# Deeper source-index prefetch and relocated gather guards in both edge sweeps

A Trainium2 kernel in raw Bass, reviewed for correctness before it was run.

## The reference

~~~python
import numpy as np
import jax
import jax.numpy as jnp
def _softmax(x, axis=-1):
    return jax.nn.softmax(x, axis=axis)
def _gelu(x):
    return jax.nn.gelu(x, approximate=True)
def _silu(x):
    return jax.nn.silu(x)
def _sigmoid(x):
    return jax.nn.sigmoid(x)
def _layernorm(x, axis=-1, eps=1e-05):
    m = jnp.mean(x, axis=axis, keepdims=True)
    v = jnp.var(x, axis=axis, keepdims=True)
    return (x - m) / jnp.sqrt(v + eps)
def _scatter_add(tgt, idx, src, axis=0):
    return tgt.at[idx].add(src)
def _segment_sum(src, seg, n):
    return jax.ops.segment_sum(src, seg, n)
kernel_name = 'mk_gnn_resnorm_d2_gnn_r8_2a0757'
def setup_inputs(seed: int=0):
    np.random.seed(seed)
    _w = jnp.asarray
    def _rec_inputs():
        import jax
        import jax.numpy as jnp
        _gk = jax.random.key(seed)
        x = -0.000202 + 1 * jax.random.normal(jax.random.fold_in(_gk, 1), (12500, 128), jnp.float32)
        src = jax.random.randint(jax.random.fold_in(_gk, 2), (200000,), 0, 12500, jnp.int32)
        dst = jax.random.randint(jax.random.fold_in(_gk, 3), (200000,), 0, 12500, jnp.int32)
        _o = jnp.argsort(dst, stable=True)
        src = src[_o]
        dst = dst[_o]
        edge_attr_128 = -4.21973e-05 + 0.999841 * jax.random.normal(jax.random.fold_in(_gk, 12), (200000, 128), jnp.float32)
        return (x, src, dst, edge_attr_128)
    x, src, dst, edge_attr_128 = _rec_inputs()
    def _L0_gnn_setup():
        import jax, jax.numpy as jnp
        import numpy as np
        N_NODES = 6250
        N_EDGES = 100000
        IN_DIM = 128
        HEADS = 4
        C = 32
        HID = HEADS * C
        NEG_SLOPE = 0.2
        LN_EPS = 1e-05
        key = jax.random.key(seed)
        ks = jax.random.split(key, 6)
        x = jax.random.normal(ks[0], (N_NODES, IN_DIM), dtype=jnp.float32)
        edge_index = jax.random.randint(ks[1], (2, N_EDGES), 0, N_NODES, dtype=jnp.int64)
        scale = 1.0 / np.sqrt(IN_DIM)
        W_l = jax.random.normal(ks[2], (IN_DIM, HID), dtype=jnp.float32) * scale
        W_r = jax.random.normal(ks[3], (IN_DIM, HID), dtype=jnp.float32) * scale
        att = jax.random.normal(ks[4], (HEADS, C), dtype=jnp.float32) * (1.0 / np.sqrt(C))
        bias = jnp.zeros((HID,), dtype=jnp.float32)
        ln_gamma = jnp.ones((HID,), dtype=jnp.float32)
        ln_beta = jnp.zeros((HID,), dtype=jnp.float32)
        return {'x': x, 'edge_index': edge_index, 'W_l': W_l, 'W_r': W_r, 'att': att, 'bias': bias, 'ln_gamma': ln_gamma, 'ln_beta': ln_beta}
    _L0_gnn_all = _L0_gnn_setup()
    _L0_gnn_in = {k: v for k, v in _L0_gnn_all.items() if k in ('W_l', 'W_r', 'att', 'bias', 'ln_gamma', 'ln_beta')}
    del _L0_gnn_all
    def _L1_gnn_setup():
        import jax, jax.numpy as jnp
        import numpy as np
        N_NODES = 12500
        N_EDGES = 75000
        D = 128
        key = jax.random.key(seed)
        ks = jax.random.split(key, 6)
        node_feat = jax.random.normal(ks[0], (N_NODES, D), dtype=jnp.float32)
        edge_feat = jax.random.normal(ks[1], (N_EDGES, D), dtype=jnp.float32)
        src = jax.random.randint(ks[2], (N_EDGES,), 0, N_NODES, dtype=jnp.int32)
        dst = jax.random.randint(ks[3], (N_EDGES,), 0, N_NODES, dtype=jnp.int32)
        lim = 1.0 / np.sqrt(D)
        W1 = jax.random.uniform(ks[4], (D, D), jnp.float32, -lim, lim)
        b1 = jnp.zeros((D,), jnp.float32)
        W2 = jax.random.uniform(ks[5], (D, D), jnp.float32, -lim, lim)
        b2 = jnp.zeros((D,), jnp.float32)
        return {'node_feat': node_feat, 'edge_feat': edge_feat, 'src': src, 'dst': dst, 'W1': W1, 'b1': b1, 'W2': W2, 'b2': b2}
    _L1_gnn_all = _L1_gnn_setup()
    _L1_gnn_in = {k: v for k, v in _L1_gnn_all.items() if k in ('W1', 'b1', 'W2', 'b2')}
    del _L1_gnn_all
    return {'x': x, 'src': src, 'dst': dst, 'edge_attr_128': edge_attr_128, 'L0_gnn_W_l': _L0_gnn_in['W_l'], 'L0_gnn_W_r': _L0_gnn_in['W_r'], 'L0_gnn_att': _L0_gnn_in['att'], 'L0_gnn_bias': _L0_gnn_in['bias'], 'L0_gnn_ln_gamma': _L0_gnn_in['ln_gamma'], 'L0_gnn_ln_beta': _L0_gnn_in['ln_beta'], 'L1_gnn_W1': _L1_gnn_in['W1'], 'L1_gnn_b1': _L1_gnn_in['b1'], 'L1_gnn_W2': _L1_gnn_in['W2'], 'L1_gnn_b2': _L1_gnn_in['b2']}
def reference(x, src, dst, edge_attr_128, L0_gnn_W_l, L0_gnn_W_r, L0_gnn_att, L0_gnn_bias, L0_gnn_ln_gamma, L0_gnn_ln_beta, L1_gnn_W1, L1_gnn_b1, L1_gnn_W2, L1_gnn_b2):
    import jax
    import jax.numpy as jnp
    def _L0_gnn_ref(x, edge_index, W_l, W_r, att, bias, ln_gamma, ln_beta):
        import jax, jax.numpy as jnp
        import numpy as np
        N_NODES = 6250
        N_EDGES = 100000
        IN_DIM = 128
        HEADS = 4
        C = 32
        HID = HEADS * C
        NEG_SLOPE = 0.2
        LN_EPS = 1e-05
        N = x.shape[0]
        loops = jnp.arange(N, dtype=edge_index.dtype)
        ei = jnp.concatenate([edge_index, jnp.stack([loops, loops])], axis=1)
        src, dst = (ei[0], ei[1])
        xl = (x @ W_l).reshape(N, HEADS, C)
        xr = (x @ W_r).reshape(N, HEADS, C)
        h = xl[src] + xr[dst]
        e = jnp.einsum('ehc,hc->eh', jax.nn.leaky_relu(h, NEG_SLOPE), att)
        emax = jax.ops.segment_max(e, dst, num_segments=N)
        emax = jnp.where(jnp.isfinite(emax), emax, 0.0)
        p = jnp.exp(e - emax[dst])
        denom = jax.ops.segment_sum(p, dst, num_segments=N)
        alpha = p / denom[dst]
        msg = alpha[:, :, None] * xl[src]
        out = jax.ops.segment_sum(msg, dst, num_segments=N).reshape(N, HID) + bias
        out = out + x
        mean = jnp.mean(out, axis=-1, keepdims=True)
        var = jnp.var(out, axis=-1, keepdims=True)
        return (out - mean) * jax.lax.rsqrt(var + LN_EPS) * ln_gamma + ln_beta
    def _L1_gnn_ref(node_feat, edge_feat, src, dst, W1, b1, W2, b2):
        import jax, jax.numpy as jnp
        import numpy as np
        N_NODES = 12500
        N_EDGES = 75000
        D = 128
        m = node_feat[src] + edge_feat
        neigh = jax.ops.segment_sum(m, dst, num_segments=node_feat.shape[0])
        h = 2.0 * node_feat + neigh
        h = h @ W1 + b1
        h = jnp.where(h > 0, h, 0.01 * h)
        return h @ W2 + b2
    edge_index = jnp.stack([src, dst])
    x = _layernorm(x + _L0_gnn_ref(x, edge_index, L0_gnn_W_l, L0_gnn_W_r, L0_gnn_att, L0_gnn_bias, L0_gnn_ln_gamma, L0_gnn_ln_beta), axis=-1)
    x = _layernorm(x + _L1_gnn_ref(x, edge_attr_128, src, dst, L1_gnn_W1, L1_gnn_b1, L1_gnn_W2, L1_gnn_b2), axis=-1)
    return x
_drawn_inputs = setup_inputs
def setup_inputs(seed=0):
    import zlib
    import numpy as np
    out = dict(_drawn_inputs(seed))
    spreads = {'L0_gnn_bias': (0.0, 0.1),
     'L0_gnn_ln_gamma': (1.0, 0.2),
     'L0_gnn_ln_beta': (0.0, 0.1),
     'L1_gnn_b1': (0.0, 0.326),
     'L1_gnn_b2': (0.0, 0.1)}
    factors = {}
    for name, (base, spread) in spreads.items():
        noise = np.random.default_rng([zlib.crc32(name.encode()), seed]).standard_normal(out[name].shape)
        drawn = base * np.exp(spread * noise) if base else spread * noise
        out[name] = jnp.asarray(drawn.astype(out[name].dtype))
    for name, factor in factors.items():
        out[name] = (out[name] * factor).astype(out[name].dtype)
    return out
~~~

## The kernel before

This version passed the check below.

Parts that the change does not touch are left out, as marked.

~~~python
from contextlib import ExitStack
import concourse.bass as bass
from concourse import mybir
F32 = mybir.dt.float32
I32 = mybir.dt.int32
ALU = mybir.AluOpType
ACT = mybir.ActivationFunctionType
AX = mybir.AxisListType
P = 128
D = 128
H = 4
C = D // H
T = 8
G = P * T
U = 4
UP = 10
R = 5
HC = C + 1
WC = H * HC + H
NA = 48
DW = D + H
BIG = 2.0 ** 112
GAT_SLOPE, MLP_SLOPE, EPS = 0.2, 0.01, 1e-5
SOFT_LINKS = 5
EXTRA = 0
LAST = 2
REAL = 12500
SPAN = 2 * P
LAG = 1
BACK = 3
AHEAD = 1
class Group:
    def __init__(self, j, c, u=U):
        self.j, self.c, self.u = j, c, u
    def __add__(self, n):
        return Group(self.j, self.c + n, self.u)
    def times(self, a, b=0):
        return a * self.c + b if self.j is None else self.j * (self.u * a) + (a * self.c + b)
    def use(self, a, b, ring=U):
        at = a * (self.c // ring) + b
        return at if self.j is None else self.j * (a * (self.u // ring)) + at
    def at_least(self, n):
        return self.j is not None or self.c >= n
def node_loop(eng, pairs, stages):
    def steps(j, numbers):
        for c in numbers:
            for stage, lag in stages:
                if j is not None or 0 <= c - lag < pairs:
                    stage(Group(j, c - lag, UP))
    steps(None, range(UP))
    with eng.Fori(0, pairs // UP - 1) as j:
        steps(j, range(UP, 2 * UP))
    steps(None, range(pairs, pairs + max(lag for _, lag in stages)))
def sweep(eng, groups, step, ends=None, layer=0, back=1):
    def part(tag, j, first, steps, lo, n):
        regs = []
        if ends is not None:
            regs = [eng.alloc_register(f"ends{layer}_{tag}_{k}") for k in range(2 * n)]
            eng.load(regs, ends[0:1, bass.ds(2 * first if j is None else j * (2 * U), 2 * n)])
        for c in steps:
            step(Group(j, c), lambda g: (regs[2 * (g.c - lo)], regs[2 * (g.c - lo) + 1]))
    part("head", None, 0, range(back), 0, max(2, back))
    with eng.Fori(0, groups // U - 1) as j:
        part("body", j, 0, range(back, U + back), 0, U + max(2, back))
    base = groups - U
    part("tail", None, base, range(base + back, groups + back), base, U)
def walk(eng, tag, groups, step, back, extra=0, wants=()):
    loops = (groups - back) // U
    pool = []
    def part(j, steps, last):
        held, used = [], 0
        for table, width, lag, limit in wants:
            lo, hi = max(steps[0] - lag, 0), min(last - lag, limit)
            n = max(hi - lo, 0) * width
            while len(pool) < used + n:
                pool.append(eng.alloc_register(f"{tag}_{len(pool)}"))
            regs, used = pool[used:used + n], used + n
            if n:
                eng.load(regs, table[0:1, bass.ds(lo * width if j is None else j * (U * width) + lo * width, n)])
            held.append((lo, width, regs))
        def near(k, g):
# ... lines 82 to 108 left out
def build(nc, a, out, edges, groups, blocks):
    nodes, real = blocks * P, REAL
    pairs = blocks // 2
    assert groups % U == 0 and groups > U and pairs % UP == 0 and pairs > UP
    assert nodes - 2 * UP * P <= real <= nodes - SPAN
    assert edges % T == 0 and 0 < groups * G - edges < G
    ctx = ExitStack()
    with ctx:
        def sb(name, shape, dt=F32):
            return ctx.enter_context(nc.sbuf_tensor(name, shape, dt))
        def pb(name, shape):
            return ctx.enter_context(nc.psum_tensor(name, shape, F32))
        xl_table = nc.dram_tensor("xl_table", (nodes, DW), F32, kind="Internal").ap()
        xr_table = nc.dram_tensor("xr_table", (nodes + P, D), F32, kind="Internal").ap()
        sums_table = nc.dram_tensor("sums_table", (nodes + P, WC), F32, kind="Internal").ap()
        e_table = nc.dram_tensor("e_table", (nodes, H), F32, kind="Internal").ap()
        x1_table = nc.dram_tensor("x1_table", (nodes, D), F32, kind="Internal").ap()
# ... lines 126 to 152 left out
        e_self = sb("e_self", [P, blocks, H])
        src_idx = [sb(f"src_idx{s}", [P, T], I32) for s in range(U)]
        rows = [sb(f"rows{s}", [P, T, DW]) for s in range(U)]
        dst_near = [sb(f"dst_near{s}", [P, T + 2], I32) for s in range(U)]
# ... lines 157 to 193 left out
        pool_waits, pe_waits, v_waits, sp_waits, act_waits = (
            nc.alloc_semaphore(n) for n in ("pool_waits", "pe_waits", "v_waits", "sp_waits", "act_waits"))
        sems = {}
        def S(name):
            if name not in sems:
                sems[name] = nc.alloc_semaphore(name)
# ... lines 200 to 238 left out
        with nc.Block() as block:
            @block.sync
            def _(sp):
# ... lines 242 to 245 left out
                def load(q):
                    if q.c % 2:
                        return
                    if q.at_least(2 * R):
                        sp.wait_ge(S("x_taken"), q.times(1, 2 - 2 * R))
                    s = q.c // 2 % R
# ... lines 252 to 260 left out
                node_loop(sp, pairs, [(load, 0), (store, 7)])
                for g in range(AHEAD):
                    sp.dma_start(src_idx[g][:, :], bass.AP(a["src"].tensor, g * G, [[T, P], [1, T]]))\
                      .then_inc(S(f"src_in0{g}"), 16)
                sp.wait_ge(S("xr_out"), 8 * pairs)
                for s in range(R):
                    sp.wait_ge(S(f"xl_out{s}"), 16 * (pairs // (2 * R)))
            @block.gpsimd
            def _(pool):
                pool.memset(ident[:, :], 0.0).then_inc(S("ident0"), 1)
                pool.wait_ge(S("ident0"), 1)
                pool.affine_select(out=ident[:, :], in_=ident[:, :], compare_op=ALU.not_equal, fill=1.0,
                                   base=0, pattern=[[-1, P]], channel_multiplier=1).then_inc(S("ident_ready"), 1)
                pool.iota(iota_i[:, :], pattern=[[1, P]], base=0, channel_multiplier=0).then_inc(S("iota_ready"), 1)
                pool.iota(ids_i[:, :], pattern=[[P, blocks]], base=0, channel_multiplier=1)\
                    .then_inc(S("iota_ready"), 1)
                def add_linear(q):
                    pool.wait_ge(S("self_summed"), q.times(1, 1))
                    e_of = e_self_pair[:, q.times(1)]
                    pool.tensor_tensor(e_of, e_of, ring_w[q.c % (2 * R)][:, :, D:DW], ALU.add).then_inc(S("e_made"), 1)
                node_loop(pool, pairs, [(add_linear, 0)])
            @block.tensor
            def _(pe):
                pe.wait_ge(S("ident_ready"), 1)
                def across(q):
                    pe.wait_ge(S(f"x_in{q.c // 2 % R}"), q.use(16, 16, 2 * R))
                    if q.at_least(2):
                        pe.wait_ge(S("xT_ready"), q.times(1, -1))
                    for b in range(2):
# ... lines 290 to 292 left out
                def product(q):
                    pe.wait_ge(S("xT_ready"), q.times(1, 1))
                    if not q.at_least(1):
                        pe.wait_ge(S("products_in"), 32)
                        pe.wait_ge(S("linear_ready"), 1)
                    if q.at_least(2):
                        pe.wait_ge(S("xr_ready"), q.times(1, -1))
                        pe.wait_ge(S("self_added"), q.times(1, -1))
# ... lines 301 to 308 left out
            def _(act):
# ... lines 310 to 331 left out
                def copy_out(q):
                    s = q.c % (2 * R)
                    act.wait_ge(S("lr_ready"), q.times(1, 1))
                    if q.at_least(2 * R):
                        act.wait_ge(S(f"xl_out{s // 2}"), q.use(16, 0, 2 * R))
                        act.wait_ge(S("e_made"), q.times(1, 1 - 2 * R))
                    act.activation(ring_w[s], lr_bank[q.c % 2][:, :, 0:DW], ACT.Copy).then_inc(S("xl_ready"), 1)
# ... lines 339 to 350 left out
            def _(v):
# ... lines 352 to 426 left out
                v.tensor_copy(firsts[:, :], firsts_bank)
        end_phase(*[f"src_in0{g}" for g in range(AHEAD)])
        SET = 1864
        room = sums[:, :, :].rearrange("p b k -> p (b k)")
# ... lines 431 to 442 left out
        sum_bank = [flat_h[1][:, 0:2 * D], flat_h[1][:, 0:2 * D], flat_h[0][:, 0:2 * D], pT1[:, 0:2 * D]]
        out_of_bank = [flat_h[1][:, 512:512 + 2 * D], flat_h[1][:, 512:512 + 2 * D], flat_h[0][:, 512:512 + 2 * D], pT2[:, 0:2 * D]]
        def at_rows(table, eng, start, width):
            at = eng.snap(start, min_val=0, max_val=nodes - SPAN)
            return bass.AP(table.tensor, at * width, [[2 * width, P], [1, 2 * width]])
        def load_rows(eng, start, k, landed):
            for at, table, width in ((at_x, a["x"], D), (at_xl, xl_table, DW), (at_pair + 2 * H, e_table, H)):
                eng.dma_start(piece(k, at, 2 * width), at_rows(table, eng, start, width)).then_inc(S(landed), 16)
        def stats_at(k0, k1):
            return msets[:, k0:k1, at_stat:at_stat + 24].rearrange("p f (b s) -> p f b s", b=2)
        def merge_phase(g):
            return 0 if not g.at_least(1) else (g.c - 1) % U + 1
        def merge_of(g):
            return Group(g.j, (g.c - 1) // U, 1)
        final = Group(None, groups // U, 1)
        neigh_t = xr[:, :, :].rearrange("p b d -> p (b d)")
        clear = -(-((blocks + 1) * P) // (groups // U))
        def left_over(eng, tag, body, left, size):
            span = [eng.alloc_register(f"{tag}_start"), eng.alloc_register(f"{tag}_count")]
            n, n16 = eng.alloc_register(f"{tag}_n"), eng.alloc_register(f"{tag}_n16")
            eng.load(span, left)
            eng.reg_mov(n16, 16)
            def one_window():
                body(span[0], lambda: eng.snap(n, min_val=1, max_val=1 << 20), lambda: eng.snap(n16, min_val=1, max_val=1 << 20))
                eng.reg_add(span[0], span[0], size)
                eng.reg_add(n16, n16, 16)
            further_windows(eng, n, span, one_window)
        def load_group(sp, g):
            s = g.c % U
            sp.wait_ge(S("dst_taken0"), g.times(1, 1))
            sp.dma_start(dst_near[s][:, :], bass.AP(a["dst"].tensor, g.times(G), [[T, P], [1, T + 2]]))\
              .then_inc(S(f"near_in0{s}"), 16)
            sp.dma_start(dst_row[s][:, 0:G + 2], bass.AP(a["dst"].tensor, g.times(G), [[0, P], [1, G + 2]]))\
              .then_inc(S(f"row_in0{s}"), 16)
        def load_sources(sp, g):
            s = g.c % U
            sp.wait_ge(S(f"rows_free0{s}"), g.use(1, 1))
            sp.dma_start(src_idx[s][:, :], bass.AP(a["src"].tensor, g.times(G), [[T, P], [1, T]]))\
              .then_inc(S(f"src_in0{s}"), 16)
        with nc.Block() as block:
            @block.sync
            def _(sp):
                base, n, n_more, home = (sp.alloc_register(r) for r in ("sp_base", "sp_n", "sp_n_more", "sp_home"))
                sp.reg_mov(n_more, 0)
                def window(first):
                    rows_at = sp.snap(first, min_val=0, max_val=nodes - 1)
                    return bass.AP(xr_table.tensor, rows_at * D, [[D, P], [1, D]])
                def step(g, near):
                    if g.j is None and g.c >= groups:
                        return
                    if merge_phase(g) == 3:
                        m = merge_of(g)
                        sp.load([home], homes[0:1, bass.ds(m.times(1), 1)])
                        wait_alone(sp, sp_waits, S("e_out"), 16)
                        wait_alone(sp, sp_waits, S("m_residual"), m.times(1, 1))
                        load_rows(sp, home, 0, "m_rows_in")
                    s = g.c % U
                    load_group(sp, g)
                    span = near(g)
                    sp.dma_start(xr_win[s][:, :], window(span[0])).then_inc(S(f"xr_in{s}"), 16)
                    sp.reg_mov(base, span[0])
                    def further():
                        sp.reg_add(base, base, P)
                        sp.reg_add(n_more, n_more, 1)
                        wait_alone(sp, sp_waits, S("xr_more_used"), sp.snap(n_more, min_val=1, max_val=1 << 20))
                        sp.dma_start(xr_more[:, :], window(base)).then_inc(S("xr_more_in"), 16)
                    further_windows(sp, n, span, further)
                    if not (g.j is None and g.c + AHEAD >= groups):
                        load_sources(sp, g + AHEAD)
                sweep(sp, groups, step, spans)
                last_homes = [sp.alloc_register(f"sp_home{k}") for k in range(LAST)]
                sp.load(last_homes, homes[0:1, spots - LAST:spots])
                for k in range(LAST):
                    load_rows(sp, last_homes[k], 1 + k, "last_rows_in")
                for s in range(BACK):
                    sp.wait_ge(S(f"rows_free0{s}"), groups // U + 1)
                    sp.dma_start(src_idx[s][:, :], bass.AP(a["src"].tensor, s * G, [[T, P], [1, T]]))\
                      .then_inc(S(f"src_in1{s}"), 16)
            @block.gpsimd
            def _(pool):
                with pool.Fori(0, groups // U) as j:
                    for s in range(U):
                        wait_alone(pool, pool_waits, S(f"src_in0{s}"), j * 16 + 16)
                        for t in range(T):
                            pool.indirect_dma_start(rows[s][:, t, :], None, xl_table[:, :],
                                                    bass.IndirectOffsetOnAxis(ap=src_idx[s][:, t:t + 1], axis=0))\
                                .then_inc(S(f"gathered0{s}"), 16)
            @block.tensor
            def _(pe):
                n, n_hide, n_in, n_sum, n_win = (pe.alloc_register(r) for r in
                                                 ("pe_n", "pe_n_hide", "pe_n_in", "pe_n_sum", "pe_n_win"))
                for r in (n_hide, n_in, n_sum, n_win):
                    pe.reg_mov(r, 0)
                count = lambda r: pe.snap(r, min_val=1, max_val=1 << 20)
                pe.sem_inc(S("xr_more_used"), 1)
                pe.sem_inc(S("node_more_used"), 1)
                pe.sem_inc(S("edge_more_used"), 1)
                pe.sem_inc(S("m_residual"), 1)
                def sources(g):
                    s, h = g.c % U, ph[0]
                    wait_alone(pe, pe_waits, S(f"gathered0{s}"), g.use(16 * T, 16 * T))
                    if g.at_least(1):
                        pe.wait_ge(S("relu_ready"), g.times(2, 0))
                    for t in range(T):
                        pe.matmul(h[:, t, :], rows[s][:, t, 0:D], ident[:, :], start=(t % 4 == 0), stop=False,
                                  is_transpose=True)
                def targets(g, span):
                    s, h = g.c % U, ph[0]
                    def product(xr_of, one_hot, stop):
                        by_tile = one_hot.rearrange("n (t p) -> n t p", t=T)
                        return [pe.matmul(h[:, k:k + 4, :], xr_of[:, :], by_tile[:, k:k + 4, :], start=False, stop=stop)
                                for k in range(0, T, 4)]
                    def further():
                        pe.reg_add(n_hide, n_hide, 1)
                        pe.reg_add(n_in, n_in, 16)
                        wait_alone(pe, pe_waits, S("node_more_made"), count(n_hide))
                        pe.wait_ge(S("xr_more_in"), count(n_in))
                        product(xr_more, node_more, False)[-1].then_inc(S("xr_more_used"), 1)
                        wait_alone(pe, pe_waits, S("xr_more_used"), count(n_hide) + 1)
                        pe.sem_inc(S("node_more_used"), 1)
                    further_windows(pe, n, span, further)
                    pe.wait_ge(S(f"xr_in{s}"), g.use(16, 16))
                    pe.wait_ge(S("node_of_made"), g.times(1, 1))
                    for ins in product(xr_win[s], node_of[g.c % 2][:, :], True):
                        ins.then_inc(S("h_ready"), 1)
                def attend(g):
                    if g.at_least(1):
                        pe.wait_ge(S("logits_made"), g.times(1, 0))
                    out_t = logit_all.rearrange("p (h t) -> p t h", t=T)
# ... lines 572 to 580 left out
                def sum_up(g, span):
# ... lines 582 to 597 left out
                    ins = visit(0)
                    if not (g.j is None and g.c + 2 >= groups):
                        ins = turn_pens(g + 2)
                    ins.then_inc(S("summed"), 1)
# ... lines 602 to 623 left out
                def step(g, near):
                    more = not (g.j is None and g.c >= groups)
                    beyond = not (g.j is None and g.c + 1 >= groups)
                    if not g.at_least(1):
                        turn_pens(g).then_inc(S("first_turned"), 1)
                        sources(g)
# ... lines 630 to 645 left out
                    if merge_phase(g) == 2:
                        merge_combine(merge_of(g), 0)
                    if g.at_least(1):
                        sum_up(g + -1, near(g + -1))
                    if beyond:
                        attend(g + 1)
                    if not g.at_least(1):
                        turn_pens(g + 1).then_inc(S("first_turned"), 1)
                    if g.at_least(1):
                        pick_last(g + -1)
                    if merge_phase(g) == 3:
# ... lines 657 to 669 left out
            def _(act):
# ... lines 671 to 684 left out
                def next_home(m):
                    act.load([home], homes[0:1, bass.ds(m.times(1, 1), 1)])
                def raise_pair(k0, k1):
                    both = msets[:, k0:k1, at_pair:at_pair + 4 * H]
# ... lines 689 to 707 left out
                def merge_out(m, k, start, f=0):
# ... lines 709 to 712 left out
                    act.dma_start(at_rows(x1_table, act, start, D), piece(k, at_out)).then_inc(S("x1_out"), 16)
                zeros = bass.AP(sums_table.tensor, 0, [[WC, P], [P * WC, blocks + 1], [1, WC]])
                act.dma_start(zeros, win[:, :].unsqueeze(1).to_broadcast([P, blocks + 1, WC]))\
                   .then_inc(S("win_out"), 16)
# ... lines 717 to 725 left out
                def keep(g, span, between):
                    def visit(k):
# ... lines 728 to 731 left out
                        act.activation(win[:, :], pA[k][:, 0:WC], ACT.Copy).then_inc(S("win_ready"), 1)
                        if k == 0 and not (g.j is None and g.c + 2 >= groups):
                            take_pens()
                        if merge_phase(g + 1) == 1:
                            wait_alone(act, act_waits, S("m_sums_in"), merge_of(g + 1).times(16, 16))
                        act.wait_ge(S("win_ready"), count(n_win))
                        at = act.snap(node, min_val=0, max_val=nodes - 1)
                        act.dma_start(bass.AP(sums_table.tensor, at * WC, [[WC, P], [1, WC]]), win[:, :])\
                           .then_inc(S("win_out"), 16)
                    def further():
# ... lines 742 to 753 left out
                def enlarge(g):
                    act.wait_ge(S(f"near_in0{g.c % U}"), g.use(16, 16))
                    act.activation(dst_big[g.c % 2][:, :], dst_near[g.c % U][:, :], ACT.Copy, scale=BIG).then_inc(S("big_made"), 1)
                def distance(g):
                    s = g.c % U
                    act.wait_ge(S(f"row_in0{s}"), g.use(16, 16))
                    act.wait_ge(S("first_made"), g.times(1, 1))
                    if g.at_least(2):
# ... lines 762 to 844 left out
            def _(v):
# ... lines 846 to 856 left out
                def first_of(g):
                    s = g.c % U
                    v.wait_ge(S(f"row_in0{s}"), g.use(16, 16))
                    v.tensor_tensor(first_node[:, s:s + 1], node_id[:, 0:1], dst_row[s][:, 1:2], ALU.add)\
                     .then_inc(S("first_made"), 1)
# ... lines 862 to 894 left out
                def weigh(g):
# ... lines 896 to 898 left out
                    v.tensor_tensor(heads[:, :, :, 0:C], rows[s][:, :, 0:D].rearrange("p t (h c) -> p t h c", h=H),
                                    weights.rearrange("p h t -> p t h").unsqueeze(3).to_broadcast([P, T, H, C]), ALU.mult)\
                     .then_inc(S(f"rows_free0{s}"), 1)
                def carry(g):
                    if g.at_least(1):
# ... lines 904 to 1044 left out
                def clear_neighbours(m):
                    n = (blocks + 1) * P - m.c * clear if m.j is None else clear
                    v.tensor_copy(neigh_t[:, bass.ds(m.times(clear), min(n, clear))], zero[:, :].to_broadcast([P, min(n, clear)]))
                def step(g, near):
                    last = g + -1
                    more = not (g.j is None and g.c >= groups)
                    if not g.at_least(1):
                        prepare(g)
                        first_of(g)
                        first_of(g + 1)
                        further_one_hots(g, near(g))
                    if more:
                        maxima(g)
                    if not (g.j is None and g.c + 1 >= groups):
                        further_one_hots(g + 1, near(g + 1))
                    if g.at_least(1):
                        carry(last)
                    if more:
                        across(g)
                    if not (g.j is None and g.c + 2 >= groups):
                        first_of(g + 2)
                    if g.at_least(1):
                        edge_one_hot(last, near(last))
                    if not (g.j is None and g.c + 1 >= groups):
                        prepare(g + 1)
                    if more:
# ... lines 1071 to 1112 left out
                    refine(0, 1, "rest_a", n()).then_inc(S("rest_a_offset"), 1)
                    wait_alone(v, v_waits, S("rest_a_normed"), n())
                    by_gamma(0).then_inc(S("rest_gamma"), 1)
                    wait_alone(v, v_waits, S("rest_residual"), n())
                    statistics(0, out_of_bank[0], "rest_b", n())
                    refine(0, 1, "rest_b", n()).then_inc(S("rest_b_offset"), 1)
                left_over(v, "v0l", rest_steps, homes[:, spots:spots + 2], SPAN)
        end_phase(*[f"src_in1{s}" for s in range(BACK)])
        stat = [sb(f"stat{s}", [P, 2, 12]) for s in range(R)]
        rooms = room
        dst_all = rooms[:, groups * T:2 * groups * T].bitcast(I32).rearrange("p (g t) -> p g t", t=T)
        rel_all = rooms[:, 2 * groups * T:3 * groups * T].rearrange("p (g t) -> p g t", t=T)
        by_tile = [t[:, :].rearrange("p (t n) -> p t n", t=T) for t in node_of]
        edge_buf = [edge_of[0][:, :, :], edge_of[1][:, :, :], by_tile[0], by_tile[1]]
        edge_more, rel_more = prod[:, :, :], dst_rel[:, :]
        attr = [dst_row[s][:, 0:G].bitcast(F32).rearrange("p (t d) -> p t d", t=T) for s in range(U)]
        banks = [t[:, 0:P] for t in (pA[0], pA[1], pT1, pT2)]
        more_bank, row_bank = ph[0][:, 0, :], ph[1][:, 0, :]
        across_bank, z_bank, out_bank = ph[0][:, 1, :], ph[0][:, T // 2, :], ph[1][:, T // 2, :]
        x1_slot = [relu_h[1][:, t, :] for t in range(U)]
        hT_slot, h_slot = [relu_h[1][:, t, :] for t in (4, 5)], [relu_h[1][:, t, :] for t in (6, 7)]
        out_slot = [relu_h[0][:, t, :] for t in range(2)]
        windows = groups + EXTRA
        left = starts[:, windows:windows + 2]
        def in_range(g, n):
            return g.j is not None or 0 <= g.c < n
        with nc.Block() as block:
            @block.sync
            def _(sp):
                sp.dma_start(dst_all, bass.AP(a["dst"].tensor, 1, [[T, P], [G, groups], [1, T]])).then_inc(S("dsts_in"), 16)
                def rows_of(start):
                    at = sp.snap(start, min_val=0, max_val=nodes - P)
                    return bass.AP(x1_table.tensor, at * D, [[D, P], [1, D]])
                def load(g, parts=P):
                    s = g.c % U
                    sp.wait_ge(S("neigh_summed"), g.times(1, 1))
                    if g.at_least(BACK):
                        sp.dma_start(src_idx[s][:, :], bass.AP(a["src"].tensor, g.times(G), [[T, P], [1, T]]))\
                          .then_inc(S(f"src_in1{s}"), 16)
                    src = bass.AP(a["edge_attr"].tensor, g.times(G * D), [[T * D, parts], [1, T * D]])
                    sp.dma_start(attr[s][0:parts].rearrange("p t d -> p (t d)"), src).then_inc(S(f"attr_in{s}"), 16)
                def load_window(k, start):
                    wait_alone(sp, sp_waits, S("x1_used"), k.times(1, 1))
                    sp.dma_start(x1_slot[k.c % U], rows_of(start)).then_inc(S(f"x1_in{k.c % U}"), 16)
                def step(g, near):
                    if in_range(g, groups):
                        load(g, P if g.j is not None else min(P, -(-(edges - g.c * G) // T)))
                    if in_range(g + -2, windows):
                        load_window(g + -2, near(0, g + -2)[0])
                walk(sp, "sp1", groups, step, BACK, EXTRA, [(starts, 1, 2, windows)])
                def load_left(start, n, n16):
                    wait_alone(sp, sp_waits, S("left_done"), n())
                    sp.dma_start(x1_slot[0], rows_of(start)).then_inc(S("left_in"), 16)
                left_over(sp, "sp1l", load_left, left, P)
            @block.gpsimd
            def _(pool):
                with pool.Fori(0, groups // U) as j:
                    for s in range(U):
                        wait_alone(pool, pool_waits, S(f"src_in1{s}"), j * 16 + 16)
                        for t in range(T):
                            pool.indirect_dma_start(rows[s][:, t, 0:D], None, x1_table[:, :],
                                                    bass.IndirectOffsetOnAxis(ap=src_idx[s][:, t:t + 1], axis=0))\
                                .then_inc(S(f"gathered1{s}"), 16)
            @block.tensor
            def _(pe):
                n, n_sum = pe.alloc_register("pe1_n"), pe.alloc_register("pe1_n_sum")
                pe.reg_mov(n_sum, 0)
                pe.sem_inc(S("neigh_summed"), U)
                def visit(bank, s, one_hot):
                    for k, m in enumerate((attr[s], rows[s][:, :, 0:D])):
                        for t in range(T):
                            ins = pe.matmul(bank, m[:, t, :], one_hot[:, t, :], start=(k == 0 and t == 0),
                                            stop=(k == 1 and t == T - 1))
                    return ins
                pe.sem_inc(S("x1_used"), U)
                pe.sem_inc(S("z_made"), 2)
                def sum_group(g, span):
                    s = g.c % U
                    def further():
                        pe.reg_add(n_sum, n_sum, 1)
                        pe.wait_ge(S("again_made"), pe.snap(n_sum, min_val=1, max_val=1 << 20))
                        visit(more_bank, s, edge_more).then_inc(S("again_summed"), 1)
                    wait_alone(pe, pe_waits, S(f"attr_in{s}"), g.use(16, 16))
                    wait_alone(pe, pe_waits, S(f"gathered1{s}"), g.use(16 * T, 16 * T))
                    further_windows(pe, n, span, further)
                    pe.wait_ge(S("added"), g.times(1, 1))
                    pe.wait_ge(S("edge_made"), g.times(1, 1))
                    visit(banks[s], s, edge_buf[s]).then_inc(S("neigh_summed"), 1)
                def product_down(h, x1):
                    pe.matmul(out_bank, ident[:, :], x1, start=True, stop=False)
                    pe.matmul(out_bank, ident[:, :], b2[:, :], start=False, stop=False)
                    return pe.matmul(out_bank, h, w2[:, :], start=False, stop=True)
                def across(k):
                    s = k.c % U
                    pe.wait_ge(S(f"x1_in{s}"), k.use(16, 16))
                    pe.wait_ge(S("hT_made"), k.times(1, 1))
                    pe.transpose(across_bank, x1_slot[s], ident[:, :]).then_inc(S("x1_across"), 1)
# ... lines 1210 to 1217 left out
                def step(g, near):
                    for stage, lag in ((across, 0), (up, 1), (down, 2)):
                        if in_range(g + -lag, windows):
                            stage(g + -lag)
                    if in_range(g, groups):
                        sum_group(g, near(0, g))
                walk(pe, "pe1", groups, step, BACK, EXTRA, [(spans, 2, 0, groups)])
                def products_left(start, n, n16):
                    wait_alone(pe, pe_waits, S("left_in"), n16())
# ... lines 1227 to 1233 left out
            def _(act):
                act.sem_inc(S("normed"), 1)
                act.sem_inc(S("rows_out"), 32)
                def out_rows(start):
                    at = act.snap(start, min_val=0, max_val=nodes - P)
                    return bass.AP(out.tensor, at * D, [[D, P], [1, D]])
                def bias_to(of, ready):
                    act.activation(of, z_bank, ACT.Identity, bias=b1[:, 0:1])
# ... lines 1242 to 1260 left out
                def step(g, near):
                    if in_range(g, windows):
                        add_b1(g)
                    if in_range(g + -1, windows):
                        finish(g + -1, near(0, g + -1)[0])
                walk(act, "act1", groups, step, 1, EXTRA, [(starts, 1, 1, windows)])
# ... lines 1267 to 1282 left out
            def _(v):
# ... lines 1284 to 1294 left out
                def nodes_from(first):
                    return neigh_t[:, bass.ds(v.snap(first, min_val=0, max_val=nodes - 1), P)]
                def one_hot(of, rel):
                    return v.tensor_tensor(of, rel.unsqueeze(2).to_broadcast([P, T, P]),
                                           row_bank.unsqueeze(1).to_broadcast([P, T, P]), ALU.is_equal)
                def rel_of(g):
                    return rel_all[:, bass.ds(g.times(1), 1), :].rearrange("p g t -> p (g t)")
                def mark(g):
                    v.wait_ge(S("neigh_summed"), g.times(1, 1))
                    one_hot(edge_buf[g.c % U], rel_of(g)).then_inc(S("edge_made"), 1)
                def mark_further(g, span):
# ... lines 1306 to 1318 left out
                def add(g, span):
                    v.wait_ge(S("neigh_summed"), g.times(1, U + 1))
                    v.tensor_tensor(nodes_from(span[0]), nodes_from(span[0]), banks[g.c % U], ALU.add)\
                     .then_inc(S("added"), 1)
# ... lines 1323 to 1347 left out
                def step(g, near):
                    if in_range(g, groups):
                        mark(g)
                    if in_range(g + -2, windows):
                        leaky(g + -2)
                    if in_range(g + -3, windows):
                        stats(g + -3)
                        invert(g + -3)
                    if in_range(g + -LAG, groups):
                        add(g + -LAG, near(1, g + -LAG))
                    if in_range(g + -1, windows):
                        h_in(g + -1, near(2, g + -1)[0])
                    if in_range(g, groups):
                        mark_further(g, near(0, g))
                walk(v, "v1", groups, step, BACK, EXTRA, [(spans, 2, 0, groups), (spans, 2, LAG, groups), (starts, 1, 1, windows)])
                def steps_left(start, n, n16):
                    st = stat[0][:, 0, :]
# ... lines 1365 to 1378 left out
def kernel(**inputs):
# ... lines 1380 to 1382 left out
    x = np.ascontiguousarray(inputs["x"])
    src, dst = np.asarray(inputs["src"]), np.asarray(inputs["dst"])
    n, edges = x.shape[0], src.shape[0]
    blocks = -(-(n + 1) // (2 * UP * P)) * 2 * UP
    groups = -(-edges // (U * G)) * U
    spare = groups * G - edges
    arrays = {
        "x": np.concatenate([x, np.zeros((blocks * P - n, D), x.dtype)]),
        "src": np.concatenate([src, np.zeros(spare, src.dtype)]),
        "dst": np.concatenate([np.full(1, -1, dst.dtype), dst, np.full(spare, blocks * P - 1, dst.dtype),
                               np.full(1, blocks * P, dst.dtype)]),
# ... lines 1394 to 1401 left out
    aps = {k: nc.dram_tensor(f"in_{k}", v.shape, mybir.dt.from_np(v.dtype), kind="ExternalInput").ap()
           for k, v in arrays.items()}
    out = nc.dram_tensor("out_x", (blocks * P, D), F32, kind="ExternalOutput").ap()
# ... lines 1405 to 1408 left out
~~~

## The change

The source-index loads are moved further ahead of the gathers that use them, so the gather queue rarely waits for a small index DMA. The index buffer is now guarded by completion of the gather that last read it (`gathered0{s}`, `gathered1{s}`). The `rows` buffer is guarded on the gather queue itself, by `rows_free0{s}` in the attention sweep and `neigh_summed` in the second sweep. The attention sweep starts with three index tiles already loaded, and the second sweep loads indices two groups ahead.

~~~diff
--- before.py
+++ after.py
@@ -27,9 +27,9 @@
 REAL = 12500
 SPAN = 2 * P
 LAG = 1
 BACK = 3
-AHEAD = 1
+AHEAD = 3
 class Group:
     def __init__(self, j, c, u=U):
         self.j, self.c, self.u = j, c, u
     def __add__(self, n):
@@ -475,9 +475,10 @@
             sp.dma_start(dst_row[s][:, 0:G + 2], bass.AP(a["dst"].tensor, g.times(G), [[0, P], [1, G + 2]]))\
               .then_inc(S(f"row_in0{s}"), 16)
         def load_sources(sp, g):
             s = g.c % U
-            sp.wait_ge(S(f"rows_free0{s}"), g.use(1, 1))
+            if g.at_least(U):
+                sp.wait_ge(S(f"gathered0{s}"), g.use(16 * T, 0))
             sp.dma_start(src_idx[s][:, :], bass.AP(a["src"].tensor, g.times(G), [[T, P], [1, T]]))\
               .then_inc(S(f"src_in0{s}"), 16)
         with nc.Block() as block:
             @block.sync
@@ -522,8 +523,9 @@
             def _(pool):
                 with pool.Fori(0, groups // U) as j:
                     for s in range(U):
                         wait_alone(pool, pool_waits, S(f"src_in0{s}"), j * 16 + 16)
+                        wait_alone(pool, pool_waits, S(f"rows_free0{s}"), j + 1)
                         for t in range(T):
                             pool.indirect_dma_start(rows[s][:, t, :], None, xl_table[:, :],
                                                     bass.IndirectOffsetOnAxis(ap=src_idx[s][:, t:t + 1], axis=0))\
                                 .then_inc(S(f"gathered0{s}"), 16)
@@ -1145,21 +1147,26 @@
                     return bass.AP(x1_table.tensor, at * D, [[D, P], [1, D]])
                 def load(g, parts=P):
                     s = g.c % U
                     sp.wait_ge(S("neigh_summed"), g.times(1, 1))
-                    if g.at_least(BACK):
-                        sp.dma_start(src_idx[s][:, :], bass.AP(a["src"].tensor, g.times(G), [[T, P], [1, T]]))\
-                          .then_inc(S(f"src_in1{s}"), 16)
                     src = bass.AP(a["edge_attr"].tensor, g.times(G * D), [[T * D, parts], [1, T * D]])
                     sp.dma_start(attr[s][0:parts].rearrange("p t d -> p (t d)"), src).then_inc(S(f"attr_in{s}"), 16)
+                def load_sources(g):
+                    s = g.c % U
+                    if g.at_least(U):
+                        sp.wait_ge(S(f"gathered1{s}"), g.use(16 * T, 0))
+                    sp.dma_start(src_idx[s][:, :], bass.AP(a["src"].tensor, g.times(G), [[T, P], [1, T]]))\
+                      .then_inc(S(f"src_in1{s}"), 16)
                 def load_window(k, start):
                     wait_alone(sp, sp_waits, S("x1_used"), k.times(1, 1))
                     sp.dma_start(x1_slot[k.c % U], rows_of(start)).then_inc(S(f"x1_in{k.c % U}"), 16)
                 def step(g, near):
                     if in_range(g, groups):
                         load(g, P if g.j is not None else min(P, -(-(edges - g.c * G) // T)))
                     if in_range(g + -2, windows):
                         load_window(g + -2, near(0, g + -2)[0])
+                    if g.at_least(1) and in_range(g + 2, groups):
+                        load_sources(g + 2)
                 walk(sp, "sp1", groups, step, BACK, EXTRA, [(starts, 1, 2, windows)])
                 def load_left(start, n, n16):
                     wait_alone(sp, sp_waits, S("left_done"), n())
                     sp.dma_start(x1_slot[0], rows_of(start)).then_inc(S("left_in"), 16)
@@ -1168,8 +1175,9 @@
             def _(pool):
                 with pool.Fori(0, groups // U) as j:
                     for s in range(U):
                         wait_alone(pool, pool_waits, S(f"src_in1{s}"), j * 16 + 16)
+                        wait_alone(pool, pool_waits, S("neigh_summed"), j * U + s + 1)
                         for t in range(T):
                             pool.indirect_dma_start(rows[s][:, t, 0:D], None, x1_table[:, :],
                                                     bass.IndirectOffsetOnAxis(ap=src_idx[s][:, t:t + 1], axis=0))\
                                 .then_inc(S(f"gathered1{s}"), 16)
~~~

## The check

The check is the build for the chip, then a run in the instruction-level simulator with its race detector on. The run must end, and the outputs must be finite and agree with the reference within bounds. The ways it can end:

A. it passes
B. a data race: two accesses to the same memory (SBUF, PSUM or DRAM) that nothing orders, a PSUM bank conflict among them
C. a semaphore race: a wait that different increments can meet, or an increment or clear that is not ordered with a wait and can change what the wait sees
D. deadlock or hang: instructions wait on each other for ever, whether the build finds the cycle, the simulator stops, or the run times out
E. NaN or inf turns up in an output or on the way
F. wrong values: finite, but they differ from the reference by more than the check allows
G. a read of memory that was never written or still holds another tile's data, or an access out of bounds
H. the build refuses the kernel: no space, an operand or instruction that the hardware rules do not allow, or a check of the builder such as low-precision accumulation
I. the chip stops the program with an error

## The review, before the run

**Sizes.** 200000 edges with `U * G` = 4096 give `groups` = 196. The `src` array is 200000 + 704 = 200704 elements, which is exactly `groups * G`. It has no tail beyond group 195.

**Attention sweep, coverage.**
- The first block loads groups 0, 1 and 2, and step 0 loads group 3.
- The body has c = 1..4 and j = 0..47, so it loads `Group(j, 4..7)`, which is 4..195.
- The tail starts at 193, where 193 + 3 >= 196, so it loads nothing. Every group is loaded once and in bounds.

**Attention sweep, semaphores.**
- `g.use(16 * T, 0)` is 128·k for the k-th reuse of a slot. That is all the gathers issued so far on that semaphore, so the index overwrite is ordered.
- `rows_free0{s}` >= j + 1 matches the old `g.use(1, 1)`. The initial credit of one is confirmed by the closing wait for `groups // U + 1`.
- At step g SP waits for the gathers of g-1, which need `weigh(g-5)`. The loads that needs were issued earlier, so there is no cycle.

**Attention sweep, lost ordering.** The `xr_win[s]` DMA has no wait of its own. SP used to pass a `rows_free0` wait before it; now it relies on `dst_taken0`. The increment is not shown. `edge_one_hot(last, ...)` very likely reads `dst_near` through the single `dst_rel` buffer. If so, `dst_taken0` comes after `maxima`, and hence after `targets` for that group. This is probably safe, with some residual race risk.

**Second sweep, semaphores.**
- `neigh_summed` starts at U, so `j * U + s + 1` waits for group g-4 to be summed before `rows[s]` is rewritten.
- The load of group 4 waits for `gathered10` >= 128, which the preloaded group 0 satisfies. Later loads wait for gathers of g-2, whose indices were issued at step g-4. No deadlock was found.

**Second sweep, coverage. This deserves the least trust.**
- `walk` is called with `BACK` = 3, so `loops = (groups - back) // U` = 193 // 4 = 48.
- Part of `walk` is not shown. The lag-3 stages and the analogous `sweep` require a head of 0..2 and a body of c = 3..6. The body therefore covers groups 3..194 and the tail starts at 195.
- The new line is `if g.at_least(1) and in_range(g + 2, groups): load_sources(g + 2)`. `in_range` returns true whenever `g.j is not None`, so it checks nothing in the body.
- On the last trip, j = 47 and c = 6, the step is group 194 and `load_sources` receives `Group(j, 8)`, which is group 4·47 + 8 = 196.
- Its wait is 128·(47 + 2) = 6272 on `gathered10`. That is exactly the total from 49 uses, so the wait passes and the DMA is issued.
- The source offset is 196·1024 = 200704, and the DMA reads 1024 elements. Every one lies past the end of `src`.
- The old code loaded `g` itself, at most 194 in the body, and left 195 to the tail. Adding two to the lookahead without shortening the loop or padding `src` breaks that bound.
- No gather consumes those indices, so values would not change. The access itself is out of bounds. A static range check on the loop variable could report it at build time.

**Other checks.**
- The preload for the second sweep still waits for `rows_free0{s}` >= 50, so it follows all earlier gathers on slots 0..2.
- Tail step 195 asks for 197 with `j` None and is correctly skipped.
- Shapes, dtypes, PSUM use and numerics are unchanged.

Chances: A 0.10, B 0.05, C 0.03, D 0.03, E 0.01, F 0.01, G 0.67, H 0.09, I 0.01.

Forecast: G.

## The result

The version read memory that it had not written, or went out of bounds.

~~~text
OOBError: RegAP byte_offset=802816 out of bounds for memref in_src with byte size max_offset=802816
~~~

## The repair

A later version passed the same check. Against the failing version:

~~~diff
--- before.py
+++ after.py
@@ -1158,20 +1158,20 @@
                       .then_inc(S(f"src_in1{s}"), 16)
                 def load_window(k, start):
                     wait_alone(sp, sp_waits, S("x1_used"), k.times(1, 1))
                     sp.dma_start(x1_slot[k.c % U], rows_of(start)).then_inc(S(f"x1_in{k.c % U}"), 16)
                 def step(g, near):
                     if in_range(g, groups):
                         load(g, P if g.j is not None else min(P, -(-(edges - g.c * G) // T)))
                     if in_range(g + -2, windows):
                         load_window(g + -2, near(0, g + -2)[0])
-                    if g.at_least(1) and in_range(g + 2, groups):
-                        load_sources(g + 2)
+                    if g.at_least(2) and in_range(g + 1, groups):
+                        load_sources(g + 1)
                 walk(sp, "sp1", groups, step, BACK, EXTRA, [(starts, 1, 2, windows)])
                 def load_left(start, n, n16):
                     wait_alone(sp, sp_waits, S("left_done"), n())
                     sp.dma_start(x1_slot[0], rows_of(start)).then_inc(S("left_in"), 16)
                 left_over(sp, "sp1l", load_left, left, P)
             @block.gpsimd
             def _(pool):
                 with pool.Fori(0, groups // U) as j:
                     for s in range(U):
~~~

## Why

**The fault.** The faulty line is in the second sweep, in SP's `step`: `if g.at_least(1) and in_range(g + 2, groups):` followed by `load_sources(g + 2)`. The test `in_range` is `return g.j is not None or 0 <= g.c < n`. Inside the hardware loop `g.j` is set, so the test is always true there. The bound is checked only for the unrolled head and tail.

**The arithmetic.** With 200000 edges and `U * G` = 4096, `groups` is 196. The padded `src` holds 196 · 1024 = 200704 int32 values, which is 802816 bytes.

SP walks the sweep with `BACK` = 3, so `loops = (groups - back) // U` is 193 // 4 = 48. The head takes steps 0 to 2 and the body takes c = 3 to 6. The last trip is j = 47, and its last step is group 4·47 + 6 = 194.

There the new code asks for `Group(j, 8)`, which is group 196. Its wait is `g.use(16 * T, 0)` = 128·47 + 256 = 6272 on `gathered10`. That equals the 49 · 128 increments the gather loop makes, so the wait can be met and does not hold the DMA back.

The DMA then starts at element `g.times(G)` = 200704, byte 802816. The message reads `byte_offset=802816` against `max_offset=802816`, so the first byte asked for is the first one past the tensor. `RegAP` agrees with an address held in a register, that is, with a step in the loop body.

Part of `walk` is left out, but the two runs fix the end of the body. The failing offset is group 196 under a lookahead of two. The repaired version, with a lookahead of one and the same unbounded test, stays in bounds. Both hold only if the last body step is group 194.

**Why the attention sweep is not the source.** Its body uses c = 1 to 4 with j up to 47, so a lookahead of three reaches group 195 and no further. Its unrolled tail is stopped by `g.c + AHEAD >= groups`. The repair leaves it alone.

**The repair.**
- `load_sources(g + 1)` makes the last body step load group 195. The tail step 195 asks for 196 with `j` None, and `in_range` refuses it.
- `g.at_least(2)` keeps the coverage exact. Groups 0 to 2 are preloaded by the previous block, head step 2 loads group 3, and the body loads 4 to 195. With `at_least(1)` kept, step 1 would have loaded group 2 a second time.

This is a cure: the access is no longer issued, and every group is still loaded once. It also gives up one group of lookahead.

The other parts of the change stay as they were in the version that passed: `AHEAD = 3`, the `gathered` guards, and the waits on `rows_free0{s}` and `neigh_summed` in the gather queue. They have nothing to do with this failure.

**Not settled.** The message does not say at what cycle the access was caught. Padding `src` by one more group would also have kept the access in bounds, but it was not run.

## On a chip

The DMA would read 4 KiB past the end of `in_src` into `src_idx[0]`, and by the code no gather uses those indices, since the gather loop makes only 196 uses. What lies past the tensor in HBM is not shown; the Trainium skill's "Debugging Trainium Hangs" names a DMA to an invalid address as a cause of an abort, so harm would depend on where the tensor is placed.

## The review in hindsight

The review was right. The deciding step was reading `in_range` as no test at all in the body and then following the last trip with numbers: "the step is group 194 and `load_sources` receives `Group(j, 8)`, which is group 4·47 + 8 = 196." It also checked that the wait of 6272 can be met, which ruled out a hang ahead of the bad access. Its source offset of 200704 elements is the 802816 bytes of the tool's message.

Part of `walk` was not printed. The review inferred the body's range from the stage lags and from `sweep`, and said so; the two runs bear it out.

Its doubt about `xr_win[s]` in the attention sweep did not turn into a failure: the later version, with those lines unchanged, passed the check.

## What to carry to other kernels

When a prefetch distance grows inside a hardware loop, compute the index it reaches on the last step of the last trip and compare it with the tensor's size. A range helper that returns true whenever the loop variable is symbolic gives no protection there; unless the tensor is padded or the index is bounded in another way, at least as many groups must come after the body as the lookahead reaches, and groups in the head do not count. A load whose data nobody consumes still fails the check if its address is out of bounds.
